# A change to a kernel

A Trainium2 kernel in raw Bass. Each change is traced through the code before it is run; then its result is given, and at the end why.

## The inputs

From the reference program:

~~~python
kernel_name = 'mk_conv_preact_d4_conv_nchw8_r4_adc212'
~~~

The reference program's inputs, by name, type and shape:

~~~text
x: float32 [2, 8, 256, 256]
L0_conv_w1: float32 [8, 256, 1024]
L0_conv_b1: float32 [8, 1024]
L0_conv_w2: float32 [8, 1024, 256]
L0_conv_b2: float32 [8, 256]
L1_conv_weight: float32 [8, 8, 3, 3]
L1_conv_bias: float32 [8]
L2_conv_w1: float32 [8, 256, 1024]
L2_conv_b1: float32 [8, 1024]
L2_conv_w2: float32 [8, 1024, 256]
L2_conv_b2: float32 [8, 256]
L3_conv_w1: float32 [8, 256, 1024]
L3_conv_b1: float32 [8, 1024]
L3_conv_w2: float32 [8, 1024, 256]
L3_conv_b2: float32 [8, 256]
~~~

## The kernel

This version passes the check below. Parts that the changes do not touch are left out, as marked.

~~~python
from contextlib import ExitStack
import concourse.bass as bass
import concourse.mybir as mybir
F32 = mybir.dt.float32
F32R = mybir.dt.float32r
ALU = mybir.AluOpType
ACT = mybir.ActivationFunctionType
AX = mybir.AxisListType
B, C, N, D, H = 2, 8, 256, 256, 1024
PART = 128
DC = D // PART
NC = N // PART
TOK = B * N
HT = H // PART
NPAIR = C // 2
LAYERS = 3
EXPERTS = LAYERS * C
BCOLS = C * HT + C * DC
GN_EPS = 1e-5
RING = 4
GROUPS = 2
SPAN = PART // GROUPS
SQUARE = 32
NSQ = PART // SQUARE
KS = 3
ROWS = PART // C
OUTR = ROWS - (KS - 1)
NBLK = -(-D // OUTR)
DP = OUTR * (NBLK - 1) + ROWS
NP = N + 2
TILES = -(-NBLK // 2)
CRING, HRING = 4, 3
BEHIND = 4
BANKS = 3
BOTH = tuple(range(B))
HALVED = (C - 1, C)
PASSES = [(E, bs) for E in range(EXPERTS) for bs in (((0,), (1,)) if E in HALVED else (BOTH,))]
UNITS = HT * len(PASSES)
FINAL = len(PASSES) - 1
def pass_of(E, b):
    return next(p for p, (e, bs) in enumerate(PASSES) if e == E and b in bs)
def first_pass(E):
    return pass_of(E, 0)
def last_pass(E):
    return pass_of(E, B - 1)
def unit(p, t):
    return HT * p + t
def halved(p):
    return len(PASSES[p][1]) == 1
def width(p):
    return N * len(PASSES[p][1])
SPLITS = [(p, b) for p, (E, bs) in enumerate(PASSES) for b in bs]
def split_no(p, b):
    return SPLITS.index((p, b))
def evicted_by(p):
    return DC * (p + 1)
PA, PB, PC, PD = (pass_of(E, b) for E in HALVED for b in range(B))
def split_steps():
    at = {}
    for p, b in SPLITS[2:]:
        if p == PD:
            at[unit(PC, 6)] = (p, b)
        elif p != PC:
            at[unit(p - 1, (4 if p == 2 else 2) + 2 * b)] = (p, b)
    return at
AHEAD = 2
def chunk(E, k):
    return (0, 1, 4, 2, 3, 5, 6, 7)[k] if E == 0 else k
def split_by(E, k):
    return 8 * E + [chunk(E, i) for i in range(8)].index(k) + 1
# ... lines 71 to 84 left out
SPLIT_AT = split_steps()
WEIGHTS_AT = weight_steps()
TURNS = (9, 11, 13, 15, 25, 27, 29, 31)
READ_BACK = {5: (0,), 6: (1, 2), 7: (3,), 8: (4, 5)}
LAST = dict(evict=0, sums=1, aggregate=1, mean=3, eps=5, scale=6)
FIRST = dict(sums=13, aggregate=13, mean=14, eps=15, scale=16, split=17, round=18)
def usual(p, sums):
    return dict(sums=sums, aggregate=unit(p, 1), mean=unit(p, 3), variance=unit(p, 5), eps=unit(p, 6), scale=unit(p, 7))
JOBS = [
# ... lines 94 to 113 left out
SECOND_SUMS = 3
SECOND_TURN = 3
PAIRS = 3
NJOBS = len(JOBS)
LAST_CONV_JOB = {b: max(J for J, (_, bs, of, _) in enumerate(JOBS) if of == 0 and b in bs) for b in range(B)}
LAST_JOB = LAST_CONV_JOB[B - 1]
FIRST_JOB = LAST_JOB + 1
def jobs_at(stage, u):
    return [J for J, job in enumerate(JOBS) if job[3].get(stage) == u]
def made_by(E):
    return (-1, 0.5, 1)[E // C]
def place(of):
    return (-1, 0, 0.5, 1).index(of)
def job_of(E, b):
    e = E % C
    return next(J for J, job in enumerate(JOBS) if job[2] == made_by(E) and e - e % 2 in job[0] and b in job[1])
def weighed(J):
    return sum(len(job[0]) * len(job[1]) for job in JOBS[:J])
def rows_back(k):
    d, end = OUTR * k, min(OUTR * (k + 1), D)
    j = 1
    parts = []
    while d < end:
        n = min(end, (d // SPAN + 1) * SPAN) - d
        parts.append((j, n, d // PART, d % PART // SPAN, d % SPAN))
        d, j = d + n, j + n
    return parts
PIECES_BACK = sum(len(rows_back(k)) for k in range(NBLK))
def blocks(q):
    b, i = divmod(q, TILES)
    first = 4 * (i // 2) + i % 2
    return b, slice(first, min(first + 3, NBLK), 2)
def blocks_in(q):
    own = blocks(q)[1]
    return range(own.start, own.stop, own.step)
def tile_width(q):
    return len(blocks_in(q))
assert sorted(k for q in range(TILES) for k in blocks_in(q)) == list(range(NBLK))
def build(nc, x, w1, b1, w2, b2, cw, cb, out):
    x1_dram = nc.dram_tensor("x1_scratch", (C, DP, TOK), F32, kind="Internal").ap()
    with ExitStack() as ctx:
        def sb(name, shape, dt=F32, where=ctx):
            return where.enter_context(nc.sbuf_tensor(name, shape, dt))
        def bank(name):
            return ctx.enter_context(nc.psum_tensor(name, [PART, 512], F32))
        def sem(name):
            return ctx.enter_context(nc.semaphore(name))
# ... lines 161 to 163 left out
        XT = sb("XT", [PART, DC, C, B, N])
# ... lines 165 to 170 left out
        XN = sb("XN", [PART, DC, B, N])
# ... lines 172 to 182 left out
        BN = sb("BN", [PART, NPAIR, B, 2, 6])
        MV = sb("MV", [PART, PAIRS, B, 2])
        DM = sb("DM", [PART, PAIRS, B])
        SQ = sb("SQ", [PART, PAIRS, B])
        Q = sb("Q", [PART, PAIRS, B])
        VE = sb("VE", [PART, PAIRS, B])
        NEG = sb("NEG", [PART, LAYERS + 1, NPAIR, 2, B])
        RS = sb("RS", [PART, LAYERS + 1, NPAIR, B])
        CST = sb("CST", [PART, B])
        shift = sb("shift", [PART, NPAIR])
        shifted = sb("shifted", [PART, C, NPAIR])
        CB = sb("CB", [PART, C, B])
# ... lines 195 to 216 left out
        BAND = sb("BAND", [PART, KS, ROWS, C], F32R)
        sb("spare_mid", [PART, 320])
        with ExitStack() as use:
            NAT = sb("NAT", [PART, NPAIR, B, 2, NC, D], F32, use)
        with ExitStack() as use:
            XFIN = sb("XFIN", [PART, 2, DC, B, N], F32, use)
            OUTT = sb("OUTT", [PART, B, NC * D], F32, use)
        XC = sb("XC", [PART, B, NBLK, NP])
        HR = sb("HR", [PART, 2, TOK])
# ... lines 226 to 228 left out
        ACC = [[bank(f"ACC_{i}_{m}") for m in range(DC)] for i in range(2)]
        STAT = bank("STAT")
        TR = bank("TR")
        ROT = [ACC[1][0], ACC[1][1], ACC[0][0], ACC[0][1]]
# ... lines 233 to 240 left out
        in_tr, in_evac_act, in_evac_dve = sem("in_tr"), sem("in_evac_act"), sem("in_evac_dve")
        bias_moved, bias_tr, bias1_t, bias2_t = sem("bias_moved"), sem("bias_tr"), sem("bias1_t"), sem("bias2_t")
        bn_done, mv_done, mean_mm, dm_done = sem("bn_done"), sem("mv_done"), sem("mean_mm"), sem("dm_done")
        sq_done = sem("sq_done")
        q_done, var_mm, ve_done, rs_done, neg_done = (sem("q_done"), sem("var_mm"), sem("ve_done"), sem("rs_done"),
                                                     sem("neg_done"))
        whi, wlo = sem("whi"), sem("wlo")
        xn_done, xhi, xlo = sem("xn_done"), sem("xhi"), sem("xlo")
        g1_done, gelu_done, hhi, hlo, g2_done = (sem("g1_done"), sem("gelu_done"), sem("hhi"), sem("hlo"),
                                                 sem("g2_done"))
        evicted = sem("evicted")
        prep = sem("prep")
        x1_out, xc_in = sem("x1_out"), sem("xc_in")
        x1_last = [sem(f"x1_last{b}") for b in range(B)]
        xc_last = [sem(f"xc_last{b}") for b in range(B)]
        cst_done, pads = sem("cst_done"), sem("pads")
        chi, clo, conv_mm, cadded = sem("chi"), sem("clo"), sem("conv_mm"), sem("cadded")
        mean_fixed, signs_done, cb_done = sem("mean_fixed"), sem("signs_done"), sem("cb_done")
        cb_made, bt2b_done, signs_mm = sem("cb_made"), sem("bt2b_done"), sem("signs_mm")
        x2_in = [sem(f"x2_in{b}") for b in range(B)]
        out_evac = sem("out_evac")
        final_in, final_done, final_dve = sem("final_in"), sem("final_done"), sem("final_dve")
        out_st = [sem(f"out_st{b}") for b in range(B)]
        block = ctx.enter_context(nc.Block())
        def wait(eng, s, value):
            if value > 0:
                eng.wait_ge(s, value)
        def of_job(J, t):
            es, bs, _, _ = JOBS[J]
            return t[:, 0:len(es), bs[0]:bs[-1] + 1]
        def stat(J, i):
            return of_job(J, STAT[:, PAIRS * B * i:PAIRS * B * (i + 1)].rearrange("p (k b) -> p k b", b=B))
        def kept(J, t):
            es, bs, of, _ = JOBS[J]
            return t[:, place(of), es[0] // 2:es[0] // 2 + len(es)]
        def acc(p, m):
            return ACC[p % 2][m][:, 0:width(p)]
        def conv_bank(q):
            return (ACC[PC % 2] + [TR])[q % BANKS]
        def w1_loaded(E):
            return 16 * min(E, C - 1) + 16 * GROUPS * max(E + 1 - C, 0)
        def w2_columns(w, E):
            return w.rearrange("p t (c g i) -> p (t c) g i", c=DC, g=GROUPS)
        def w2_stored(w, E):
            if E < C or E == EXPERTS - 1:
                return w2_columns(w, E)
            return w.rearrange("p t (c i g) -> p (t c) g i", c=DC, g=GROUPS)
        def bank_of(i):
            return ROT[i % 4 if i < 6 else i % 2]
        def evacuated(i):
            return (in_evac_dve, i // 2 - 2) if i % 2 == 0 else (in_evac_act, i // 2 + 3)
        def stored(e):
            return 16 * NSQ * e
        def same_slot(p):
            E, bs = PASSES[p]
            return [pass_of(E - 2, b) for b in bs] if E >= 2 else []
        @block.sync
        def _(sp):
            def load_second(e):
                for b in range(B):
                    sp.dma_start(NAT[:, 1, b, e], x[b, 2 + e].rearrange("(c p) d -> p c d", p=PART)
                                 ).then_inc(x_second[e], 16)
            def load_squares(g, e):
                for b in range(B):
                    for k in range(NSQ):
                        own = x[b, 2 * g + e, 0, SQUARE * k:SQUARE * (k + 1)]
                        runs = bass.AP(tensor=own.tensor, offset=own.offset,
                                       ap=[[N // SQUARE * D, SQUARE], [PART, N // SQUARE * DC], [1, SQUARE]])
                        sp.dma_start(NAT[SQUARE * k:SQUARE * (k + 1), g, b, e].rearrange("p c d -> p (c d)")
                                     .rearrange("p (a r) -> p a r", r=SQUARE), runs).then_inc(x_in[g], 16)
            def load_biases():
                for f in range(LAYERS):
                    sp.dma_start(bias1_rows[:, f, :], b1[f].rearrange("e (t p) -> (e t) p", p=PART)).then_inc(bias_in, 16)
                    sp.dma_start(bias2_rows[C * DC * f:C * DC * (f + 1)], b2[f].rearrange("e (c p) -> (e c) p", p=PART)
                                 ).then_inc(bias_in, 16)
            def load_w1(E):
                f, e = divmod(E, C)
                wait(sp, wlo, split_by(E - 1, 3) if E else 0)
                if f == 0:
                    sp.dma_start(W1raw[:], w1[f][e].rearrange("(c p) h -> p c h", p=PART)).then_inc(w1_in, 16)
                    return
                for g in range(GROUPS):
                    sp.dma_start(W1raw[g:PART:GROUPS], w1[f][e].rearrange("(c g i) h -> g i c h", g=GROUPS, i=SPAN)[g]
                                 ).then_inc(w1_in, 16)
            def load_w2(E):
                f, e = divmod(E, C)
                wait(sp, wlo, 8 * E)
                sp.dma_start(W2raw[:], w2[f][e].rearrange("(t p) d -> p t d", p=PART)).then_inc(w2_in, 16)
# ... lines 329 to 349 left out
            def load_conv():
                for i in range(C):
                    sp.dma_start(conv_rep[i:PART:C], cw[:, i].rearrange("o a b -> o (a b)").unsqueeze(0)
                                 .broadcast_to([ROWS, C, KS * KS])).then_inc(conv_in, 16)
                sp.dma_start(conv_out[:], cw.rearrange("o i a b -> o (i a b)").unsqueeze(0)
                             .broadcast_to([ROWS, C, C * KS * KS])).then_inc(conv_in, 16)
                sp.dma_start(conv_bias[:], cb.unsqueeze(0).broadcast_to([PART, C])).then_inc(conv_in, 16)
            def store_x1(e, bs, done):
                sp.wait_ge(evicted, evicted_by(pass_of(e, bs[-1])))
                cols = slice(bs[0] * N, (bs[-1] + 1) * N)
                rows = x1_dram[e, :, cols].rearrange("r (b n) -> r b n", n=N)
                for i, b in enumerate(bs):
                    sp.dma_start(rows[1:D + 1, i].rearrange("(c p) n -> p c n", p=PART), XT[:, :, e, b]
                                 ).then_inc(done, 16)
                    sp.dma_start(rows[D + 1:DP, i], XT[PART - 1:PART, DC - 1, e, b].unsqueeze(1)
                                 .broadcast_to([1, DP - D - 1, N])).then_inc(done, 16)
                sp.dma_start(rows[0:1], XT[0:1, 0, e, bs[0]:bs[-1] + 1]).then_inc(done, 16)
            def load_xc(e, bs, stored, value, done):
                if e == 0:
                    sp.wait_ge(in_turned, B * C // 2)
                sp.wait_ge(stored, value)
                for b in bs:
                    first = x1_dram[e, 0:ROWS, b * N:(b + 1) * N]
                    windows = bass.AP(tensor=first.tensor, offset=first.offset,
                                      ap=[[TOK, ROWS], [OUTR * TOK, NBLK], [1, N]])
                    sp.dma_start(XC[e:PART:C, b, :, 1:N + 1], windows).then_inc(done, 16)
            def give_back(q):
                b, own = blocks(q)
                sp.wait_ge(cadded, q + 1)
                for j, n, c, g, i in rows_back(own.start):
                    sp.dma_start(XT[GROUPS * i + g:GROUPS * (i + n):GROUPS, c, :, b],
                                 XC[j * C:(j + n) * C, b, own.start, 1:N + 1]).then_inc(x2_in[b], 16)
            for E in range(3, C + 1):
                store_x1(E - 3, BOTH, x1_out)
# ... lines 384 to 392 left out
            store_x1(C - 2, BOTH, x1_out)
            load_xc(C - 2, BOTH, x1_out, 80 * (C - 1), xc_in)
            for b in range(B):
                store_x1(C - 1, (b,), x1_last[b])
                if b == B - 1:
                    for q in range(2):
                        give_back(q)
                load_xc(C - 1, (b,), x1_last[b], 48, xc_last[b])
            for q in range(2, B * TILES):
                give_back(q)
            load_w1(C + 1)
            load_w2(C + 1)
            for E in range(C + 2, 2 * C):
                load_w1(E)
                load_w2(E)
            def store_out(e, b, n):
                if e == C - 1 and b == B - 1:
                    sp.wait_ge(final_dve, 1)
                else:
                    sp.wait_ge(out_evac, 2 * n - 1 + b)
                if e == C - 1:
                    sp.dma_start(out[b, e].rearrange("(c p) d -> p c d", p=PART),
                                 OUTT[:, b].rearrange("p (c d) -> p c d", c=NC)).then_inc(out_st[b], 16)
                    return
                run = SQUARE // GROUPS
                for k in range(NSQ):
                    own = out[b, e, 0, run * k:run * (k + 1)]
                    runs = bass.AP(tensor=own.tensor, offset=own.offset,
                                   ap=[[N // SQUARE * D, SQUARE], [SPAN, N // SQUARE * D // SPAN], [1, run]])
                    sp.dma_start(runs, OUTT[SQUARE * k:SQUARE * (k + 1), b].rearrange("p (a o) -> p a o", o=run)
                                 ).then_inc(out_st[b], 16)
            for e in range(C):
                load_w1(2 * C + e)
                if e >= 3:
                    store_out(e - 3, 0, e - 2)
                load_w2(2 * C + e)
                if e >= 3:
                    store_out(e - 3, 1, e - 2)
            for e in range(C - 3, C):
                for b in range(B):
                    store_out(e, b, e + 1)
            for b in range(B):
                sp.wait_ge(out_st[b], stored(C - 1) + 16)
        @block.gpsimd
        def _(pool):
            nc.gpsimd.memset(ident[:], 0.0).then_inc(diag_zero, 1)
            nc.gpsimd.memset(ones_mean[:], 1.0 / PART).then_inc(consts, 1)
            nc.gpsimd.memset(half[:], -0.5).then_inc(consts, 1)
            nc.gpsimd.memset(diag[:], 0.0).then_inc(diag_zero, 1)
            nc.gpsimd.memset(member[:], 0.0).then_inc(diag_zero, 1)
            pool.wait_ge(diag_zero, 1)
            nc.gpsimd.affine_select(out=ident[:], in_=ident[:], compare_op=ALU.not_equal, fill=1.0, base=0,
                                    pattern=[[-1, PART]], channel_multiplier=1).then_inc(consts, 1)
            pool.wait_ge(diag_zero, 3)
            for kw in range(KS):
                nc.gpsimd.affine_select(out=diag[:, kw], in_=diag[:, kw], compare_op=ALU.not_equal, fill=1.0,
                                        base=C * (1 - kw), pattern=[[-1, C], [-C, ROWS]], channel_multiplier=1
                                        ).then_inc(consts, 1)
            nc.gpsimd.affine_select(out=member[:], in_=member[:], compare_op=ALU.not_equal, fill=1.0, base=0,
                                    pattern=[[-2, NPAIR], [-1, 2], [-C, ROWS]], channel_multiplier=1
                                    ).then_inc(consts, 1)
            def rstd(J):
                es, bs, of, _ = JOBS[J]
                pool.wait_ge(ve_done, J + 1)
                nc.gpsimd.tensor_tensor(kept(J, RS)[:, :, bs[0]:bs[-1] + 1], of_job(J, VE), of_job(J, half), ALU.pow
                                        ).then_inc(rs_done, 1)
            def double_edges(b):
                pool.wait_ge(xc_in, 16 * B * (C - 1))
                pool.wait_ge(xc_last[b], 16)
                nc.gpsimd.tensor_copy(XC[:, b, :, 0:1], XC[:, b, :, 1:2]).then_inc(pads, 1)
                nc.gpsimd.tensor_copy(XC[:, b, :, NP - 1:NP], XC[:, b, :, N:N + 1]).then_inc(pads, 1)
                pool.wait_ge(pads, 2 + 2 * b)
            for J in range(NJOBS):
                rstd(J)
                if J == 0:
                    pool.wait_ge(bias_in, 16 * 2 * LAYERS)
                    nc.gpsimd.tensor_copy(bias2_apart[:].rearrange("r (i g) -> r g i", g=GROUPS),
                                          bias2_rows[:].rearrange("r (g i) -> r g i", g=GROUPS)).then_inc(bias_moved, 1)
                for b in range(B):
                    if J == LAST_CONV_JOB[b]:
                        double_edges(b)
        @block.scalar
        def _(act):
            def x_evac(i):
                e, b = divmod(i, B)
                act.wait_ge(in_tr, i + 1)
                src = bank_of(i)
                nc.scalar.activation(XT[:, :, e, b], src[:].rearrange("p (c n) -> p c n", c=DC), ACT.Copy
                                     ).then_inc(in_evac_act, 1)
            def w_hi(E, k):
                par, free = E % 2, HT * (last_pass(E - 2) + 1) if E >= 2 else 0
                k = chunk(E, k)
                if k < 4:
                    hh, c = divmod(k, DC)
                    if E == 0:
                        act.wait_ge(w1_first[hh], 16)
                    else:
                        act.wait_ge(w1_in, w1_loaded(E))
                    wait(act, g1_done, free)
                    at = slice(hh * 512, hh * 512 + 512)
                    dst, src = W1h[:, par, c, at], W1raw[:, c, at]
                else:
                    if E == 0:
                        act.wait_ge(w2_first[(k - 4) // 2], 16)
                    else:
                        act.wait_ge(w2_in, 16 * E)
                    wait(act, g2_done, free)
                    at = slice(2 * (k - 4), 2 * (k - 4) + 2)
                    dst, src = w2_stored(W2h[:, par, at], E), w2_columns(W2raw[:, at], E)
                nc.scalar.activation(dst, src, ACT.Copy).then_inc(whi, 1)
            def x_hi(p, b):
                E = PASSES[p][0]
                par = E % 2
                act.wait_ge(xn_done, split_no(p, b) + 1)
                if E >= 2:
                    act.wait_ge(g1_done, HT * (pass_of(E - 2, b) + 1))
                nc.scalar.activation(Xh[:, par, :, b], XN[:, :, b], ACT.Copy).then_inc(xhi, 1)
            def gelu(u):
                p, t = divmod(u, HT)
                E, n = PASSES[p][0], width(p)
                f, e = divmod(E, C)
                act.wait_ge(g1_done, u + 1)
                wait(act, hlo, u - 1)
                act_of_layer = ACT.Gelu if f == LAYERS - 1 else ACT.Gelu_apprx_tanh
                col = HT * e + t
                nc.scalar.activation(HR[:, u % 2, 0:n], G1[u % 2][:, 0:n], act_of_layer,
                                     bias=BT1[:, f, col:col + 1]).then_inc(gelu_done, 1)
                act.wait_ge(gelu_done, u + 1)
                wait(act, g2_done, u - RING + 1)
                nc.scalar.activation(Hh[:, u % RING, 0:n], HR[:, u % 2, 0:n], ACT.Copy
                                     ).then_inc(hhi, 1)
            def conv_high(q):
                b, own = blocks(q)
                w = tile_width(q)
                if q == 0:
                    act.wait_ge(prep, 5 + KS + KS * (KS + 2))
                if q % TILES == 0:
                    act.wait_ge(pads, 2 + 2 * b)
                    act.wait_ge(cst_done, 2 + 2 * b)
                wait(act, conv_mm, q - HRING + 1)
                nc.scalar.activation(Ch[:, q % HRING, 0:w], XC[:, b, own], ACT.Copy, scale=CST[:, b:b + 1]
                                     ).then_inc(chi, 1)
            def give_back(q):
                b, own = blocks(q)
                if tile_width(q) < 2:
                    return
                act.wait_ge(cadded, q + 1)
                for j, n, c, g, i in rows_back(blocks_in(q)[-1]):
                    nc.scalar.dma_start(XT[GROUPS * i + g:GROUPS * (i + n):GROUPS, c, :, b],
                                        XC[j * C:(j + n) * C, b, blocks_in(q)[-1], 1:N + 1]).then_inc(x2_in[b], 16)
            for e in range(2):
                nc.scalar.dma_start(NAT[:, 0, 1, e], x[1, e].rearrange("(c p) d -> p c d", p=PART)
                                    ).then_inc(x_first[B * e + 1], 16)
            act.wait_ge(consts, 2)
            nc.scalar.activation(gelu_table[:], half[:, 0], ACT.Gelu_apprx_tanh)
            for i in range(4):
                x_evac(i)
            for k in range(2):
                w_hi(0, k)
            x_hi(0, 0)
            act.wait_ge(bias_tr, LAYERS)
            nc.scalar.activation(BT1[:], TR[:, 0:LAYERS * C * HT].rearrange("p (f c) -> p f c", f=LAYERS), ACT.Copy
                                 ).then_inc(bias1_t, 1)
            x_evac(4)
            act.wait_ge(bias1_t, 1)
            for u in range(UNITS):
                p, t = divmod(u, HT)
                E = PASSES[p][0]
                if u == unit(PC, 0):
                    for q in range(B * TILES):
                        conv_high(q)
                        if q >= BEHIND:
                            give_back(q - BEHIND)
                        if q == FIRST["round"]:
                            x_hi(PC, 0)
                    for q in range(B * TILES - BEHIND, B * TILES):
                        give_back(q)
                gelu(u)
                for weight in WEIGHTS_AT.get(u, ()):
                    w_hi(*weight)
                if u in SPLIT_AT:
                    x_hi(*SPLIT_AT[u])
                if u == SECOND_TURN:
                    x_evac(6)
            act.wait_ge(final_done, 1)
            act.wait_ge(out_st[0], stored(C - 1))
            nc.scalar.activation(OUTT[:, 0], ACC[FINAL % 2][0][:], ACT.Copy
                                 ).then_inc(out_evac, 1)
        @block.vector
        def _(dve):
            def x_evac(i):
                e, b = divmod(i, B)
                dve.wait_ge(in_tr, i + 1)
                nc.vector.tensor_copy(XT[:, :, e, b], bank_of(i)[:].rearrange("p (c n) -> p c n", c=DC)
                                      ).then_inc(in_evac_dve, 1)
            def turn_in(g, i):
                e, b = divmod(i, B)
                if i == 0:
                    dve.wait_ge(x_in[g], 16 * 2 * B * NSQ)
                src = NAT[:, g, b, e].rearrange("p c d -> p (c d)").rearrange("p (s c r) -> p c s r", c=DC, r=SQUARE)
                for c in range(DC):
                    ins = nc.vector.transpose(XT[:, c, 2 * g + e, b].rearrange("p (i s) -> p s i", i=SQUARE), src[:, c])
                ins.then_inc(in_turned, 1)
            summed, fixed = [0], [0]
            def sums_of_rows(g, i):
                e, b = divmod(i, B)
                dve.wait_ge(*((x_first[i], 16) if g == 0 else (x_second[e], 16 * B)))
                nc.vector.bn_stats(BN[:, g, b, e], NAT[:, g, b, e].rearrange("p c d -> p (c d)")).then_inc(bn_done, 1)
                summed[0] += 1
            def sums(J, e, channels=(0, 1)):
                _, bs, of, _ = JOBS[J]
                for b in bs:
                    for i in channels:
                        if of == -1:
                            dve.wait_ge(in_turned, 2 * e - 4)
                        if of == 0:
                            dve.wait_ge(evicted, evicted_by(pass_of(e + i, b)))
                        elif of == 0.5:
                            dve.wait_ge(x2_in[b], 16 * PIECES_BACK)
                        elif of == 1:
                            dve.wait_ge(evicted, evicted_by(pass_of(C + e + i, b)))
                        nc.vector.bn_stats(BN[:, e // 2, b, i], XT[:, :, e + i, b]).then_inc(bn_done, 1)
                        summed[0] += 1
                if of == 0.5:
                    dve.wait_ge(bn_done, summed[0])
                    for b in bs:
                        dve.wait_ge(cb_done, b + 1)
                        for i in channels:
                            at = BN[:, e // 2, b, i, 1:5:3]
                            nc.vector.tensor_scalar(at, at, CB[:, e + i, b:b + 1], None, ALU.add).then_inc(mean_fixed, 1)
                            fixed[0] += 1
            def aggregate(J):
                es, bs, of, _ = JOBS[J]
                dve.wait_ge(bn_done, summed[0])
                wait(dve, mean_fixed, fixed[0])
                for k, e in enumerate(es):
                    for b in bs:
                        nc.vector.bn_aggr(MV[:, k, b], BN[:, e // 2, b].rearrange("p i s -> p (i s)")).then_inc(mv_done, 1)
            def deviate(J):
# ... lines 632 to 636 left out
                if of != 0.5:
                    nc.vector.tensor_scalar(neg[:, :, 0], stat(J, 0), -1.0, None, ALU.mult).then_inc(neg_done, 1)
                else:
                    bias = CB[:, es[0]:es[-1] + 2, bs[0]:bs[-1] + 1].rearrange("p (k i) b -> p k i b", i=2)
                    nc.vector.tensor_tensor(neg, bias, stat(J, 0).unsqueeze(2).broadcast_to([PART, len(es), 2, len(bs)]),
# ... lines 642 to 646 left out
            def add_eps(J):
                dve.wait_ge(var_mm, J + 1)
                wait(dve, rs_done, J)
                nc.vector.tensor_scalar(of_job(J, VE), stat(J, 1), GN_EPS, None, ALU.add).then_inc(ve_done, 1)
            def w_lo(E, k):
                par = E % 2
                dve.wait_ge(whi, 8 * E + k + 1)
                k = chunk(E, k)
                if k < 4:
                    hh, c = divmod(k, DC)
                    at = slice(hh * 512, hh * 512 + 512)
                    dst, src, high = W1l[:, par, c, at], W1raw[:, c, at], W1h[:, par, c, at]
                else:
                    at = slice(2 * (k - 4), 2 * (k - 4) + 2)
                    dst, high = w2_stored(W2l[:, par, at], E), w2_stored(W2h[:, par, at], E)
                    src = w2_columns(W2raw[:, at], E)
                nc.vector.tensor_tensor(dst, src, high.bitcast(F32), ALU.subtract).then_inc(wlo, 1)
            def norm(p, b):
                E = PASSES[p][0]
                J = job_of(E, b)
                l, g = place(made_by(E)), E % C // 2
                i = E % 2 if made_by(E) == 0.5 else 0
                dve.wait_ge(neg_done, J + 1)
                dve.wait_ge(rs_done, J + 1)
                nc.vector.tensor_scalar(XN[:, :, b], XT[:, :, E % C, b], NEG[:, l, g, i, b:b + 1],
                                        RS[:, l, g, b:b + 1], ALU.add, ALU.mult).then_inc(xn_done, 1)
            def round_at_once(p, b):
                E = PASSES[p][0]
                J = job_of(E, b)
                l, g = place(made_by(E)), E % C // 2
                dve.wait_ge(neg_done, J + 1)
                dve.wait_ge(rs_done, J + 1)
                nc.vector.tensor_scalar(Xh[:, E % 2, :, b], XT[:, :, E % C, b], NEG[:, l, g, 0, b:b + 1],
                                        RS[:, l, g, b:b + 1], ALU.add, ALU.mult).then_inc(xhi, 1)
            def x_lo(p, b):
                par = PASSES[p][0] % 2
                if p == 0:
                    dve.wait_ge(xn_done, b + 1)
                dve.wait_ge(xhi, split_no(p, b if p else B - 1) + 1)
                nc.vector.tensor_tensor(Xl[:, par, :, b], XN[:, :, b],
                                        Xh[:, par, :, b].bitcast(F32), ALU.subtract).then_inc(xlo, 1)
            def h_lo(u):
                n = width(u // HT)
                dve.wait_ge(hhi, u + 1)
                nc.vector.tensor_tensor(Hl[:, u % RING, 0:n], HR[:, u % 2, 0:n],
                                        Hh[:, u % RING, 0:n].bitcast(F32), ALU.subtract).then_inc(hlo, 1)
            def evict(p, bs=None):
                E, bs = PASSES[p][0], bs or PASSES[p][1]
                f, e = divmod(E, C)
                dve.wait_ge(g2_done, HT * (p + 1))
                parts = [(b,) for b in bs] if f == 1 else [bs]
                if f == 1:
                    dve.wait_ge(bt2b_done, bs[-1] + 1)
                for m in range(DC):
                    for part in parts:
                        own = slice(part[0], part[-1] + 1)
                        first = part[0] - PASSES[p][1][0]
                        cols = slice(first * N, (first + len(part)) * N)
                        at = XT[:, m, e, own]
                        dst = XFIN[:, E % 2, m, own] if f == LAYERS - 1 else at
                        bias = BT2B[:, part[0], e, m:m + 1] if f == 1 else BT2[:, f, e, m:m + 1]
                        ins = nc.vector.scalar_tensor_tensor(dst, acc(p, m)[:, cols].rearrange("p (b n) -> p b n", n=N),
                                                             bias, at, ALU.add, ALU.add)
                    ins.then_inc(evicted, 1)
            def turn_out(E, b):
                n = E - 2 * C
                dve.wait_ge(evicted, evicted_by(len(PASSES) - EXPERTS + E))
                wait(dve, out_st[b], stored(n))
                for c in range(DC):
                    dst = OUTT[:, b].rearrange("p (s c g o) -> p c s o g", c=DC, g=GROUPS, o=SQUARE // GROUPS)[:, c]
                    ins = nc.vector.transpose(dst, XFIN[:, E % 2, c, b].rearrange("p (i s) -> p s i", i=SQUARE))
                ins.then_inc(out_evac, 1)
            def add_final_bias():
                e = C - 1
                for m in range(DC):
                    at = XT[:, m, e]
                    nc.vector.tensor_scalar(at, at, BT2[:, LAYERS - 1, e, m:m + 1], None, ALU.add).then_inc(final_in, 1)
            def to_partitions(b):
                dve.wait_ge(neg_done, LAST_CONV_JOB[b] + 1)
                dve.wait_ge(rs_done, LAST_CONV_JOB[b] + 1)
                nc.vector.tensor_tensor(of_group[:], RS[:, place(0), :, b], group[:], ALU.mult).then_inc(cst_done, 1)
                dve.wait_ge(cst_done, 2 * b + 1)
                nc.vector.tensor_reduce(CST[:, b:b + 1], of_group[:], AX.X, ALU.add).then_inc(cst_done, 1)
# ... lines 730 to 760 left out
            def signs_of_pairs():
                own = conv_out[:].rearrange("p (g t) -> p g t", g=NPAIR)
                dve.wait_ge(prep, 5 + KS)
                nc.vector.tensor_scalar(own_neg[:], own, 0.0, None, ALU.is_lt).then_inc(signs_done, 1)
                dve.wait_ge(signs_done, 1)
                nc.vector.scalar_tensor_tensor(own_sign[:], own, 0.0, own_neg[:], ALU.is_gt, ALU.subtract
                                               ).then_inc(signs_done, 1)
                nc.vector.tensor_reduce(channel[:], member[:].rearrange("p g i j -> p (g i) j"), AX.X, ALU.add
# ... lines 769 to 776 left out
            def signs_everywhere():
                dve.wait_ge(signs_mm, 1)
                nc.vector.tensor_scalar(signs[:], STAT[:, 64:64 + C * NPAIR].rearrange("p (o g) -> p o g", o=C),
                                        float(C), None, ALU.mult).then_inc(signs_done, 1)
            def band(kh):
                before = 5 + KS + kh * (KS + 2)
                dve.wait_ge(prep, before)
                sign = conv_sign[:].rearrange("p o (a b) -> p a b o", a=KS)
                for kw in range(KS):
                    nc.vector.tensor_tensor(band_tap[:, kw],
                                            sign[:, kh, kw:kw + 1].broadcast_to([PART, ROWS, C]),
                                            mask[:, kw].unsqueeze(2).broadcast_to([PART, ROWS, C]), ALU.mult
                                            ).then_inc(prep, 1)
                dve.wait_ge(prep, before + KS)
                nc.vector.tensor_tensor(band_sum[:], band_tap[:, 0], band_tap[:, 1], ALU.add).then_inc(prep, 1)
                dve.wait_ge(prep, before + KS + 1)
                nc.vector.tensor_tensor(BAND[:, kh], band_sum[:], band_tap[:, 2], ALU.add).then_inc(prep, 1)
            def conv_low(q):
                b, own = blocks(q)
                w = tile_width(q)
                dve.wait_ge(chi, q + 1)
                wait(dve, conv_mm, q - CRING + 1)
                nc.vector.scalar_tensor_tensor(Cl[:, q % CRING, 0:w], XC[:, b, own], CST[:, b:b + 1],
                                               Ch[:, q % HRING, 0:w].bitcast(F32), ALU.mult, ALU.subtract
                                               ).then_inc(clo, 1)
            def conv_add(q):
                b, own = blocks(q)
                w = tile_width(q)
                dve.wait_ge(conv_mm, q + 1)
                at = XC[:, b, own, 1:N + 1]
                nc.vector.scalar_tensor_tensor(at, conv_bank(q)[:, 0:w * N].rearrange("p (k n) -> p k n", k=w),
                                               conv_mean[:, 0:1], at, ALU.mult, ALU.add).then_inc(cadded, 1)
            def beside_tile(q):
# ... lines 810 to 829 left out
                if q == FIRST["scale"]:
                    norm(PC, 0)
                if q == FIRST["split"]:
                    x_lo(PC, 0)
            for i in range(2 * B):
                sums_of_rows(0, i)
# ... lines 836 to 841 left out
            norm(0, 0)
            round_at_once(0, 1)
            norm(0, 1)
            for b in range(B):
                x_lo(0, b)
            x_evac(5)
            def take_biases():
                dve.wait_ge(bias_tr, LAYERS + 2)
                n = C * DC
                for f in range(LAYERS):
                    at = LAYERS * C * HT + (f if f == 0 else LAYERS + f) * n
                    nc.vector.tensor_copy(BT2[:, f], TR[:, at:at + n].rearrange("p (e m) -> p e m", e=C)
                                          ).then_inc(bias2_t, 1)
                dve.wait_ge(bias2_t, LAYERS)
            for u in range(UNITS):
                p, t = divmod(u, HT)
                E = PASSES[p][0]
                for J in jobs_at("aggregate", u):
                    if u not in JOBS[J][3].get("sums", {}).values():
                        aggregate(J)
                if u == unit(PC, 0):
                    conv_low(0)
                    for q in range(B * TILES):
                        if q + 1 < B * TILES:
                            conv_low(q + 1)
                        conv_add(q)
                        beside_tile(q)
                if t == 2 and p > 0 and p != PC:
                    evict(p - 1)
                for J in jobs_at("aggregate", u):
                    if "early" in JOBS[J][3]:
                        sums(J, JOBS[J][0][0], (1,))
                        aggregate(J)
                h_lo(u)
                for weight in WEIGHTS_AT.get(u, ()):
                    w_lo(*weight)
                for J in range(NJOBS):
                    es, bs, of, steps = JOBS[J]
                    if steps.get("early") == u:
                        sums(J, es[0], (0,))
                    if "early" not in steps:
                        for e in es:
                            if steps.get("sums", {}).get(e) == u:
                                sums(J, e)
                                if steps["aggregate"] == u:
                                    aggregate(J)
                    if steps.get("mean") == u:
                        deviate(J)
                    if steps.get("eps") == u:
                        add_eps(J)
                    if steps.get("scale") == u:
                        for b in range(B):
                            if J == LAST_CONV_JOB[b]:
                                to_partitions(b)
                if u + 1 in SPLIT_AT:
# ... lines 897 to 901 left out
                    x_lo(*SPLIT_AT[u])
                if u == SECOND_TURN:
                    x_evac(7)
                    take_biases()
                if SECOND_SUMS <= u < SECOND_SUMS + 2 * B:
                    sums_of_rows(1, u - SECOND_SUMS)
                for b in range(B):
                    if u == (unit(PB, 6), unit(PC, 1))[b]:
                        biases_of(b)
                if u == unit(FINAL - 1, 6):
                    add_final_bias()
                if E > 2 * C and t in (3, 5):
                    turn_out(E - 1, (t - 3) // 2)
                if u in TURNS:
                    turn_in(*divmod(TURNS.index(u) + 4 * B, 2 * B))
                if E == 5 and t == 6:
                    signs_and_means()
                if E == 6 and t in (5, 7):
                    (signs_of_pairs if t == 5 else signs_everywhere)()
                if E == 6 and t in (2, 4, 6):
                    band(t // 2 - 1)
            dve.wait_ge(final_done, B)
            dve.wait_ge(out_st[B - 1], stored(C - 1))
            nc.vector.tensor_copy(OUTT[:, B - 1], ACC[FINAL % 2][B - 1][:]
                                  ).then_inc(final_dve, 1)
        @block.tensor
        def _(pe):
            def x_transpose(i):
                e, b = divmod(i, B)
                if i < 2 * B:
                    pe.wait_ge(x_first[i], 16)
                else:
                    pe.wait_ge(x_second[e - 2], 16 * B)
                if i in (4, 5):
                    pe.wait_ge(in_evac_act, i - 3)
                elif i > 5:
                    pe.wait_ge(*evacuated(i - 1))
                dst = bank_of(i)
                for c in range(DC):
                    for r in range(NC):
                        at = c * N + r * PART
                        ins = nc.tensor.transpose(dst[:, at:at + PART],
                                                  NAT[:, e // 2, b, e % 2, r, c * PART:(c + 1) * PART], ident[:])
                ins.then_inc(in_tr, 1)
            def stay_busy(n):
                for _ in range(n):
                    nc.tensor.matmul(G1[1][:, 0:PART], ident[:], ones_mean[:], start=True, stop=True)
            def mean_over_partitions(J):
                pe.wait_ge(mv_done, weighed(J + 1))
                wait(pe, ve_done, J)
                nc.tensor.matmul(stat(J, 0), ones_mean[:], of_job(J, MV)[:, :, :, 0], start=True, stop=True
                                 ).then_inc(mean_mm, 1)
            def variance_over_partitions(J):
                pe.wait_ge(q_done, J + 1)
                pe.wait_ge(neg_done, J + 1)
                nc.tensor.matmul(stat(J, 1), ones_mean[:], of_job(J, Q), start=True, stop=True).then_inc(var_mm, 1)
            def g1(u):
# ... lines 959 to 961 left out
                wait(pe, gelu_done, u - 1)
                col = slice(t * PART, (t + 1) * PART)
                parts = [(w, xx, c) for c in range(DC) for w, xx in ((W1l, Xh), (W1h, Xl), (W1h, Xh))]
                if t == 0:
# ... lines 966 to 970 left out
                for i, (w, xx, c) in enumerate(parts):
                    if t == 0 and i == 2 * DC:
                        pe.wait_ge(xlo, split_no(p, bs[-1]) + 1)
                    rhs = xx[:, par, c, bs[0]:bs[-1] + 1].rearrange("p b n -> p (b n)")
                    ins = nc.tensor.matmul(G1[u % 2][:, 0:n], w[:, par, c, col], rhs,
                                           start=i == 0, stop=i == len(parts) - 1)
                ins.then_inc(g1_done, 1)
            def first_steps():
                pe.wait_ge(whi, 2)
                pe.wait_ge(xhi, B)
                for i, (w, xx) in enumerate(((W1h, Xh), (W1l, Xh), (W1h, Xl))):
# ... lines 982 to 985 left out
                    for u in range(2):
                        for c in range(DC):
                            ins = nc.tensor.matmul(G1[u][:], w[:, 0, c, u * PART:(u + 1) * PART],
                                                   xx[:, 0, c].rearrange("p b n -> p (b n)"),
                                                   start=i == 0 and c == 0, stop=i == 2 and c == DC - 1)
                        if i == 2:
                            ins.then_inc(g1_done, 1)
            def g2(u):
                p, t = divmod(u, HT)
# ... lines 995 to 998 left out
                if t == 0:
# ... lines 1000 to 1002 left out
                    if p == 1:
                        for i in (7, 8):
                            pe.wait_ge(*evacuated(i))
                    if p == PC:
                        pe.wait_ge(cadded, B * TILES)
                high, low = Hh[:, u % RING, 0:n], Hl[:, u % RING, 0:n]
                for m in range(DC):
                    col = slice(m * PART, (m + 1) * PART)
                    nc.tensor.matmul(acc(p, m), W2l[:, par, t, col], high, start=t == 0, stop=False)
                    nc.tensor.matmul(acc(p, m), W2h[:, par, t, col], high, start=False, stop=False)
                pe.wait_ge(hlo, u + 1)
                for m in range(DC):
                    col = slice(m * PART, (m + 1) * PART)
                    ins = nc.tensor.matmul(acc(p, m), W2h[:, par, t, col], low, start=False, stop=t == HT - 1)
                ins.then_inc(g2_done, 1)
            def final_residual(b):
                if b == 0:
                    pe.wait_ge(final_in, DC)
                    pe.wait_ge(evicted, evicted_by(FINAL - 2))
                for r in range(NC):
                    for c in range(DC):
                        at = r * D + c * PART
                        nc.tensor.matmul(ACC[FINAL % 2][b][:, at:at + PART].rearrange("p (g i) -> p i g", g=GROUPS),
                                         XT[:, c, C - 1, b, r * PART:(r + 1) * PART], ident[:],
                                         start=r == 0 and c == 0, stop=False, is_transpose=True)
            def final_g2(u):
                t = u % HT
                par = PASSES[FINAL][0] % 2
                pe.wait_ge(hhi, u + 1)
                if t % 2 == 0:
                    pe.wait_ge(wlo, split_by(PASSES[FINAL][0], 4 + t // 2))
                pe.wait_ge(hlo, u + 1)
                for b in range(B):
                    for r in range(NC):
                        own = slice(b * N + r * PART, b * N + (r + 1) * PART)
                        for i, (high, w) in enumerate(((Hh, W2l), (Hh, W2h), (Hl, W2h))):
                            ins = nc.tensor.matmul(ACC[FINAL % 2][b][:, r * D:(r + 1) * D], high[:, u % RING, own],
                                                   w[:, par, t], start=False,
                                                   stop=t == HT - 1 and r == NC - 1 and i == 2)
                    if t == HT - 1:
                        ins.then_inc(final_done, 1)
                if t < HT - 1:
                    ins.then_inc(g2_done, 1)
            def conv_tile(q):
                w = tile_width(q)
                if q == 0:
                    pe.wait_ge(prep, 5 + KS + KS * (KS + 2))
                    pe.wait_ge(evicted, evicted_by(PA))
                pe.wait_ge(chi, q + 1)
                wait(pe, cadded, q - BANKS + 1)
                parts = [(xx, ring, kh) for xx, ring in ((Ch, HRING), (Cl, CRING)) for kh in range(KS)]
                for i, (xx, ring, kh) in enumerate(parts):
                    if i == KS:
                        pe.wait_ge(clo, q + 1)
                    ins = nc.tensor.matmul(conv_bank(q)[:, 0:w * N].rearrange("p (k n) -> p k n", k=w),
                                           BAND[:, kh].rearrange("p j o -> p (j o)"),
                                           xx[:, q % ring, 0:w, kh:kh + N], start=i == 0, stop=i == len(parts) - 1)
                ins.then_inc(conv_mm, 1)
            pe.wait_ge(consts, 3)
            stay_busy(5)
            for i in range(4):
                x_transpose(i)
# ... lines 1065 to 1076 left out
            def turn_biases():
                n = LAYERS * C * DC
                pe.wait_ge(bias1_t, 1)
                pe.wait_ge(bias_moved, 1)
                for i, rows in enumerate((bias2_rows, bias2_apart)):
                    at = LAYERS * C * HT + i * n
                    nc.tensor.transpose(TR[:, at:at + n], rows[:], ident[0:n, 0:n]).then_inc(bias_tr, 1)
            for u in range(UNITS):
                p, t = divmod(u, HT)
                E = PASSES[p][0]
                if u == unit(PC, 0):
                    g2(u - 2)
                    conv_tile(0)
                    g2(u - 1)
                    for q in range(1, B * TILES):
# ... lines 1092 to 1096 left out
                        if q == FIRST["mean"]:
                            pe.wait_ge(gelu_done, unit(PC, 0))
                            stay_busy(6)
                            mean_over_partitions(FIRST_JOB)
                        if q == FIRST["mean"] + 1:
                            variance_over_partitions(FIRST_JOB)
                if u >= 2:
                    g1(u)
                if p == FINAL and t >= 2:
                    final_g2(u - 2)
                elif u >= 2 and not (p == PC and t < 2):
                    g2(u - 2)
                if p == FINAL and t < B:
                    final_residual(t)
                if u == SECOND_TURN:
# ... lines 1112 to 1127 left out
_INS = {"x": (B, C, N, D)}
# ... lines 1129 to 1132 left out
def kernel(**inputs):
# ... lines 1134 to 1138 left out
    for name, shape in _INS.items():
        arrays[f"in_{name}"] = np.ascontiguousarray(inputs[name])
        t[name] = nc.dram_tensor(f"in_{name}", shape, F32, kind="ExternalInput").ap()
    out = nc.dram_tensor("out_x", (B, C, N, D), F32, kind="ExternalOutput").ap()
# ... lines 1143 to 1148 left out
~~~

## The check

Each version is built for the chip and then run in the instruction-level simulator with its race detector on. The run must end, and the outputs must be finite and agree with the reference within bounds. A version can fail by a data race, a semaphore race, a deadlock, NaN or inf, wrong values, a read of memory that it has not written, or a refusal by the build. The simulator fills memory that was never written with NaN and refuses most reads of bytes that still belong to an earlier tile.

## Change 1, to the kernel above

~~~diff
--- before.py
+++ after.py
@@ -259,7 +259,8 @@
         cb_made, bt2b_done, signs_mm = sem("cb_made"), sem("bt2b_done"), sem("signs_mm")
         x2_in = [sem(f"x2_in{b}") for b in range(B)]
         out_evac = sem("out_evac")
-        final_in, final_done, final_dve = sem("final_in"), sem("final_done"), sem("final_dve")
+        final_in, final_done = sem("final_in"), sem("final_done")
+        final_act, final_dve = sem("final_act"), sem("final_dve")
         out_st = [sem(f"out_st{b}") for b in range(B)]
         block = ctx.enter_context(nc.Block())
         def wait(eng, s, value):
@@ -411,8 +412,9 @@
                 else:
                     sp.wait_ge(out_evac, 2 * n - 1 + b)
                 if e == C - 1:
-                    sp.dma_start(out[b, e].rearrange("(c p) d -> p c d", p=PART),
-                                 OUTT[:, b].rearrange("p (c d) -> p c d", c=NC)).then_inc(out_st[b], 16)
+                    own = slice(1 if b == B - 1 else 0, NC)
+                    sp.dma_start(out[b, e].rearrange("(c p) d -> p c d", p=PART)[:, own],
+                                 OUTT[:, b].rearrange("p (c d) -> p c d", c=NC)[:, own]).then_inc(out_st[b], 16)
                     return
                 run = SQUARE // GROUPS
                 for k in range(NSQ):
@@ -432,7 +434,7 @@
                 for b in range(B):
                     store_out(e, b, e + 1)
             for b in range(B):
-                sp.wait_ge(out_st[b], stored(C - 1) + 16)
+                sp.wait_ge(out_st[b], stored(C - 1) + 16 * (b + 1))
         @block.gpsimd
         def _(pool):
             nc.gpsimd.memset(ident[:], 0.0).then_inc(diag_zero, 1)
@@ -560,13 +562,16 @@
                 E = PASSES[p][0]
                 if u == unit(PC, 0):
                     for q in range(B * TILES):
-                        conv_high(q)
+                        if q > 0:
+                            conv_high(q)
                         if q >= BEHIND:
                             give_back(q - BEHIND)
                         if q == FIRST["round"]:
                             x_hi(PC, 0)
                     for q in range(B * TILES - BEHIND, B * TILES):
                         give_back(q)
+                if u + 1 == unit(PC, 0):
+                    conv_high(0)
                 gelu(u)
                 for weight in WEIGHTS_AT.get(u, ()):
                     w_hi(*weight)
@@ -578,6 +583,12 @@
             act.wait_ge(out_st[0], stored(C - 1))
             nc.scalar.activation(OUTT[:, 0], ACC[FINAL % 2][0][:], ACT.Copy
                                  ).then_inc(out_evac, 1)
+            act.wait_ge(final_done, 2)
+            act.wait_ge(out_st[B - 1], stored(C - 1))
+            nc.scalar.activation(OUTT[:, B - 1, 0:D], ACC[FINAL % 2][B - 1][:, 0:D], ACT.Copy).then_inc(final_act, 1)
+            act.wait_ge(final_act, 1)
+            nc.scalar.dma_start(out[B - 1, C - 1].rearrange("(c p) d -> p c d", p=PART)[:, 0], OUTT[:, B - 1, 0:D]
+                                ).then_inc(out_st[B - 1], 16)
         @block.vector
         def _(dve):
             def x_evac(i):
@@ -860,7 +871,6 @@
                     if u not in JOBS[J][3].get("sums", {}).values():
                         aggregate(J)
                 if u == unit(PC, 0):
-                    conv_low(0)
                     for q in range(B * TILES):
                         if q + 1 < B * TILES:
                             conv_low(q + 1)
@@ -872,6 +882,8 @@
                     if "early" in JOBS[J][3]:
                         sums(J, JOBS[J][0][0], (1,))
                         aggregate(J)
+                if u + 1 == unit(PC, 0):
+                    conv_low(0)
                 h_lo(u)
                 for weight in WEIGHTS_AT.get(u, ()):
                     w_lo(*weight)
@@ -920,9 +932,9 @@
                     (signs_of_pairs if t == 5 else signs_everywhere)()
                 if E == 6 and t in (2, 4, 6):
                     band(t // 2 - 1)
-            dve.wait_ge(final_done, B)
+            dve.wait_ge(final_done, B + 1)
             dve.wait_ge(out_st[B - 1], stored(C - 1))
-            nc.vector.tensor_copy(OUTT[:, B - 1], ACC[FINAL % 2][B - 1][:]
+            nc.vector.tensor_copy(OUTT[:, B - 1, D:NC * D], ACC[FINAL % 2][B - 1][:, D:NC * D]
                                   ).then_inc(final_dve, 1)
         @block.tensor
         def _(pe):
@@ -1039,8 +1051,8 @@
                             ins = nc.tensor.matmul(ACC[FINAL % 2][b][:, r * D:(r + 1) * D], high[:, u % RING, own],
                                                    w[:, par, t], start=False,
                                                    stop=t == HT - 1 and r == NC - 1 and i == 2)
-                    if t == HT - 1:
-                        ins.then_inc(final_done, 1)
+                        if t == HT - 1 and (b == B - 1 or r == NC - 1):
+                            ins.then_inc(final_done, 1)
                 if t < HT - 1:
                     ins.then_inc(g2_done, 1)
             def conv_tile(q):
~~~

### Trace

1. The hunks, in order.
 - Semaphore list: adds `final_act`; `final_in`, `final_done` and `final_dve` stay.
 - `store_out`, e = 7: for b = 1 the sync store covers only c = 1 (`own = slice(1, 2)`); b = 0 keeps both halves.
 - Sync tail: expects `out_st[b]` at `stored(7) + 16 * (b + 1)`.
 - Scalar loop: `conv_high(0)` moves from the start of u = `unit(PC, 0)` to the preceding unit, before `gelu`.
 - Scalar tail: new copy of `ACC[1][1][:, 0:D]` to `OUTT[:, 1, 0:D]`, then a DMA into `out[1, 7]`, adding to `out_st[1]`.
 - Vector loop: `conv_low(0)` moves one unit earlier, before `h_lo`.
 - Vector tail: waits `final_done >= 3`, copies only columns D to 2D.
 - `final_g2`: `final_done` increments move inside the r loop.

2. Constants. HALVED = (7, 8), so passes 0 to 6 are experts 0 to 6, pass 7 is (7, b0), 8 is (7, b1), 9 is (8, b0), 10 is (8, b1). Thus PA = 7, PB = 8, PC = 9 and `unit(PC, 0)` = 72. There are 26 passes, so FINAL = 25, `FINAL % 2` = 1 and UNITS = 208. The final accumulators are the banks `ACC[1][0]` and `ACC[1][1]`. `stored(7)` = 16 * 4 * 7 = 448.

3. Can the moved `conv_high(0)` deadlock? It now runs at u = 71 before `gelu(71)`. It waits `prep >= 5 + 3 + 15 = 23`; the last band is made at E = 6, t = 6, which is u = 54, so that is met. It waits `pads >= 2`, from `double_edges(0)`, which needs `xc_last[0]`. That load follows `store_x1(7, (0,))`, which waits for `evicted_by(7)` = 16. The Vector engine evicts pass 7 at u = 66 (p = 8, t = 2). No circle there.

4. It also waits `cst_done >= 2`, from `to_partitions(0)` at the "scale" step of `LAST_CONV_JOB[0]`. The Vector engine now waits for `chi >= 1` in `conv_low(0)` at u = 71, before that unit's job steps. If the scale step were u = 71, the two engines would wait on each other; at u = 70 or earlier they would not. The entries of JOBS are left out, so the step cannot be read. `biases_of(0)` runs at `unit(PB, 6)` = 70, but its body is left out too. This stays open and is not counted as a finding.

5. Does the early split disturb the rings? `conv_high(0)` writes `Ch[:, 0]` and `conv_low(0)` writes `Cl[:, 0]`, with no earlier tile in either ring. In the u = 72 loop the scalar skips q = 0 and the vector starts with `conv_low(1)`, so `chi` and `clo` keep their counts in order. `conv_tile(0)` waits `chi >= 1` and `clo >= 1`. `XC` at b = 0 is complete through `pads`, whose producer waited on all of `xc_in` (16 * 2 * 7 = 224) and on `xc_last[0]`. The address placement of `Ch` and `Cl` is left out. On the printed lines this closes.

6. PE's final increments. At u = 207, t = 7, the order is b = 0, r = 0: no increment; b = 0, r = 1: `final_done` 1; b = 1, r = 0: `final_done` 2; b = 1, r = 1: `final_done` 3. The condition `(b == B - 1 or r == NC - 1)` gives these three. The increment sits on each group's last matmul, and the Trainium skill's TensorE page states that matmuls complete in program order, so value 2 means columns 0:256 of `ACC[1][1]` are final.

7. Values: is the first half really complete at 2? The transposes of `final_residual(1)` and the earlier t steps precede it on the same queue, and only r = 1 matmuls follow, on columns 256:512. None has `start=True`. The data in 0:256 is right.

8. What does PE do after value 2? It issues three matmuls into `ACC[1][1][:, 256:512]`, for `(Hh, W2l)`, `(Hh, W2h)`, `(Hl, W2h)`. `bank(name)` is `[PART, 512]` F32, 2 KiB per partition, one whole PSUM bank. Both halves are therefore in the same bank, in all four quadrants.

9. The scalar tail runs `act.wait_ge(final_done, 2)`, `act.wait_ge(out_st[B - 1], stored(C - 1))`, then reads `ACC[FINAL % 2][B - 1][:, 0:D]`. Does any line order this read after the r = 1 matmuls? `out_st[1]` at 448 comes from stores of e = 0 to 6, unrelated to PE's last step. The preceding scalar copy of `ACC[1][0]` waited only for `final_done >= 1` and for `out_st[0]` at 448. PE has no wait between r = 0 and r = 1. So a PE write and a ScalarE read of one bank × quadrant are unordered. The Trainium skill's PSUM page says such a pair raises PSUM_COLLISION even at disjoint columns, and that the guard must be per bank and quadrant, not per address.

10. Could timing keep them apart? The preceding scalar copy takes 512 columns, and six PE matmuls of 256 columns follow value 1. Both last roughly 0.6 µs, so nothing separates them reliably, and duration is not an ordering in any case.

11. A second pair in the same bank: the vector tail waits `final_done >= 3` and `out_st[1] >= 448`, then reads `ACC[1][1][:, D:NC * D]`. It does not wait for `final_act`, and the scalar read does not wait for it. ScalarE and VectorE reads of one bank × quadrant are unordered; that page counts read against read as a collision too. Before the change only the Vector engine read this bank, after every matmul.

12. How do other places treat a shared bank? `turn_biases` waits `bias1_t` before writing other columns of TR than the scalar reads, and `variance_over_partitions` waits `neg_done` before writing other columns of STAT. The new tail has no such line.

13. Remaining places. `OUTT[:, 1, 0:D]` is written by the scalar after 448, which covers prior stores out of it; the vector writes the other half. The scalar DMA waits `final_act >= 1`, the sync store waits `final_dve >= 1`, and each reads only its own half. The DRAM halves c = 0 and c = 1 are disjoint.

14. Semaphore counts: `out_st[1]` ends at 448 + 16 + 16 = 480, and the tail waits 448 + 32 = 480. For b = 0 it is 464 against 464. Can the vector's wait for 448 be met by the scalar DMA's increments? That DMA is issued only after the scalar itself saw 448, so no. `out_evac` reaches 14 + 1 = 15, the value `2 * 8 - 1 + 0` asks for.

15. Weighing. The counts, values and SBUF/DRAM halves hold. The fault is in the last step: bank `ACC[1][1]` is read by ScalarE after `final_done` 2 while PE may still write it, and read by VectorE beside ScalarE. No line orders either pair, on any schedule. The possible circle at u = 71 depends on unprinted job steps and ranks below. The forecast is a race report for a PSUM bank conflict.

Verdict before the run: it fails with a data race (chance of passing: 12 in 100).

### Result

The version failed with a data race.

~~~text
PsumBankConflict: PSUM bank conflict (core 0): Activation READ(ACC_1_1) and the earlier PE WRITE(ACC_1_1) both use PSUM bank 5, partitions 0-31, and nothing orders them: the earlier instruction is PE instruction #2757 and engine Activation is only synchronized with PE instructions through #2754.
Prior Instruction I-8020 :  PE Matmult out=[dt.float32@ACC_1_1_set+256:[[512, 128], [1, 256]]] in=[dt.float32r@W2h_set+3840:[[4096, 128], [1, 256]], dt.float32r@Hl_set+1920:[[2048, 128], [1, 128]]] start_tensor_calc=False stop_tensor_calc=True tile_size=(128, 128) tile_position=(0, 0)  update:S[final_done]++1
Current Instruction I-2526 : ACT Activation wait:S[out_st1]>=448 out=[dt.float32@OUTT_set+512:[[1024, 128], [1, 256]]] in=[dt.float32@ACC_1_1_set:[[512, 128], [1, 256]], 0, 1, 0] func=ActivationFunctionType.Copy  update:S[final_act]++1
~~~

## Trying a fix

Steps 8 and 9 found it: PE #2757, the `Hl`/`W2h` matmul at `ACC_1_1`+256, can still write bank 5 when ACT, synchronized only through #2754, reads. Step 11's pair of reads in that bank needs curing too, so the r = 1 half moves to `TR`.

~~~diff
--- before.py
+++ after.py
@@ -279,4 +279,6 @@
         def conv_bank(q):
             return (ACC[PC % 2] + [TR])[q % BANKS]
+        def final_bank(b, r):
+            return TR if b == B - 1 and r == NC - 1 else ACC[FINAL % 2][b]
         def w1_loaded(E):
             return 16 * min(E, C - 1) + 16 * GROUPS * max(E + 1 - C, 0)
@@ -935,5 +937,5 @@
             dve.wait_ge(final_done, B + 1)
             dve.wait_ge(out_st[B - 1], stored(C - 1))
-            nc.vector.tensor_copy(OUTT[:, B - 1, D:NC * D], ACC[FINAL % 2][B - 1][:, D:NC * D]
+            nc.vector.tensor_copy(OUTT[:, B - 1, D:NC * D], TR[:, D:NC * D]
                                   ).then_inc(final_dve, 1)
         @block.tensor
@@ -1035,7 +1037,7 @@
                     for c in range(DC):
                         at = r * D + c * PART
-                        nc.tensor.matmul(ACC[FINAL % 2][b][:, at:at + PART].rearrange("p (g i) -> p i g", g=GROUPS),
+                        nc.tensor.matmul(final_bank(b, r)[:, at:at + PART].rearrange("p (g i) -> p i g", g=GROUPS),
                                          XT[:, c, C - 1, b, r * PART:(r + 1) * PART], ident[:],
-                                         start=r == 0 and c == 0, stop=False, is_transpose=True)
+                                         start=c == 0 and (b == B - 1 or r == 0), stop=False, is_transpose=True)
             def final_g2(u):
                 t = u % HT
@@ -1049,7 +1051,7 @@
                         own = slice(b * N + r * PART, b * N + (r + 1) * PART)
                         for i, (high, w) in enumerate(((Hh, W2l), (Hh, W2h), (Hl, W2h))):
-                            ins = nc.tensor.matmul(ACC[FINAL % 2][b][:, r * D:(r + 1) * D], high[:, u % RING, own],
+                            ins = nc.tensor.matmul(final_bank(b, r)[:, r * D:(r + 1) * D], high[:, u % RING, own],
                                                    w[:, par, t], start=False,
-                                                   stop=t == HT - 1 and r == NC - 1 and i == 2)
+                                                   stop=t == HT - 1 and (b == B - 1 or r == NC - 1) and i == 2)
                         if t == HT - 1 and (b == B - 1 or r == NC - 1):
                             ins.then_inc(final_done, 1)
~~~

ScalarE reads `ACC[1][1]` after its last write at `final_done` 2, and VectorE reads `TR` after 3, so no bank is shared. `TR` gets its own start, and both halves get a stop. PE already waited for `cadded` at `B * TILES`, after the last printed reads of `TR`. The remaining risk is a use of `TR` on a left-out line, or a later fault. The circle of step 4 is unlikely, since ACT reached its tail. Passing is likely. Chance of passing: 87 in 100.

The patched version passed the check.

The run confirms that the patched version, which was not run on a chip, is free of the reported conflict and that `TR` can take the r = 1 half. Left-out uses of `TR`, named as a risk, did no harm in the simulator. No run tested the separate `start` and `stop` terms alone. The patch cures the fault and keeps both tail copies and both early calls. It gives up only `TR` as a free bank in the last pass.

## Why change 1 failed

The rule is the Trainium skill's on PSUM: two engines must be ordered per bank and quadrant, whichever columns they touch. Before the change the tail was protected because the Vector engine alone read this bank there, after a `final_done` that counted TensorE's last matmul into it. On a chip (not run) an overlap would raise PSUM_COLLISION and mostly corrupt the values read; timing alone would decide whether the accesses overlap.

The trace in hindsight. Steps 8 and 9 decided it. The recounted increments 1, 2, 3 and the values 448, 464 and 480 hold.

One phrase in step 11 is false as written: "Before the change only the Vector engine read this bank". The scalar `x_evac(1)` reads `bank_of(1)`, which is `ROT[1]`, `ACC[1][1]`; the claim holds only for the kernel's tail.

Step 11's second pair, Activation against Vector, is not named by the message; the patched version puts the two reads in different banks, so no run tested that pair alone. Steps 4 and 5 rested on left-out JOBS entries and buffer placement. The patched version keeps both early calls, so the result settles that they neither deadlock nor race in the simulator.

To carry over. When the evacuation of a PSUM bank is split by columns so that one half is read early, check that every TensorE write to that bank in the quadrants that are read, whatever its columns, and every other engine's access to them, is ordered with the new read. A semaphore value that proves only the read columns final is not enough.
